# Ordering of the query-rotation reads across the Activation, DVE and Pool engines in the latent attention phase, with full-partition rotation on Pool

A Trainium2 kernel in raw Bass, reviewed for correctness before it was run.

## The reference

~~~python
import numpy as np
import jax
import jax.numpy as jnp
def _softmax(x, axis=-1):
    return jax.nn.softmax(x, axis=axis)
def _gelu(x):
    return jax.nn.gelu(x, approximate=True)
def _silu(x):
    return jax.nn.silu(x)
def _sigmoid(x):
    return jax.nn.sigmoid(x)
def _layernorm(x, axis=-1, eps=1e-05):
    m = jnp.mean(x, axis=axis, keepdims=True)
    v = jnp.var(x, axis=axis, keepdims=True)
    return (x - m) / jnp.sqrt(v + eps)
def _scatter_add(tgt, idx, src, axis=0):
    return tgt.at[idx].add(src)
def _segment_sum(src, seg, n):
    return jax.ops.segment_sum(src, seg, n)
kernel_name = 'mk_seq_postln_d2_jaxref_r8_d08b66'
def setup_inputs(seed: int=0):
    np.random.seed(seed)
    _w = jnp.asarray
    def _L0_attn_setup():
        import jax, jax.numpy as jnp
        import numpy as np
        EPS = 1e-15
        HEAD_DIM = 32
        PAD_VAL = 1.0
        key = jax.random.key(seed)
        k1, k2, k3, k4 = jax.random.split(key, 4)
        B, N, C = (2, 512, 256)
        s = 1.0 / np.sqrt(C).astype(np.float32)
        x = jax.random.normal(k1, (B, N, C), jnp.float32)
        w_qkv = jax.random.normal(k2, (3 * C, C), jnp.float32) * s
        w_proj = jax.random.normal(k3, (C, C), jnp.float32) * s
        b_proj = jax.random.normal(k4, (C,), jnp.float32) * 0.01
        return {'x': x, 'w_qkv': w_qkv, 'w_proj': w_proj, 'b_proj': b_proj}
    _L0_attn_in = _L0_attn_setup()
    def _L0_ffn_setup():
        import jax, jax.numpy as jnp
        import numpy as np
        TOP_K = 4
        NUM_EXPERTS = 16
        key = jax.random.key(seed)
        ks = jax.random.split(key, 6)
        B, S, H, I, E = (2, 128, 256, 224, NUM_EXPERTS)
        return {'x': jax.random.normal(ks[0], (B, S, H), dtype=jnp.float32), 'router_w': jax.random.normal(ks[1], (E, H), dtype=jnp.float32) * 0.02, 'expert_bias': jnp.zeros((E,), dtype=jnp.float32), 'gate_proj': jax.random.normal(ks[2], (E, H, I), dtype=jnp.float32) * 0.02, 'up_proj': jax.random.normal(ks[3], (E, H, I), dtype=jnp.float32) * 0.02, 'down_proj': jax.random.normal(ks[4], (E, I, H), dtype=jnp.float32) * 0.02}
    _L0_ffn_in = _L0_ffn_setup()
    def _L1_attn_setup():
        import jax, jax.numpy as jnp
        import numpy as np
        B, S, E, H = (2, 256, 256, 16)
        NOPE, ROPE, VD = (128, 64, 128)
        QH = NOPE + ROPE
        LORA = 64
        ROPE_THETA = 10000.0
        EPS = 1e-06
        def _rope(xp, cos, sin):
            d2 = xp.shape[-1] // 2
            x1, x2 = (xp[..., :d2], xp[..., d2:])
            return jnp.concatenate([x1 * cos - x2 * sin, x2 * cos + x1 * sin], axis=-1)
        key = jax.random.key(seed)
        ks = jax.random.split(key, 5)
        sd = lambda n: 1.0 / np.sqrt(n)
        return {'x': jax.random.normal(ks[0], (B, S, E), jnp.float32), 'wq': jax.random.normal(ks[1], (E, H * QH), jnp.float32) * sd(E), 'wkv_a': jax.random.normal(ks[2], (E, LORA + ROPE), jnp.float32) * sd(E), 'wkv_b': jax.random.normal(ks[3], (LORA, H * (NOPE + VD)), jnp.float32) * sd(LORA), 'wo': jax.random.normal(ks[4], (H * VD, E), jnp.float32) * sd(H * VD), 'kv_norm_scale': jnp.ones((LORA,), jnp.float32)}
    _L1_attn_in = _L1_attn_setup()
    def _L1_ffn_setup():
        import jax, jax.numpy as jnp
        import numpy as np
        DIM = 256
        HID = 704
        ZERO_POINT = 128.0
        def _qlinear(x, wq, scale):
            W = (wq.astype(jnp.float32) - ZERO_POINT) * scale[:, None]
            return jnp.einsum('bsd,hd->bsh', x, W)
        key = jax.random.key(seed)
        ks = jax.random.split(key, 7)
        B, S = (4, 256)
        sg = jax.random.uniform(ks[1], (HID,)) * (0.02 / np.sqrt(DIM)) + 0.0001
        su = jax.random.uniform(ks[3], (HID,)) * (0.02 / np.sqrt(DIM)) + 0.0001
        sd = jax.random.uniform(ks[5], (DIM,)) * (0.02 / np.sqrt(HID)) + 0.0001
        return {'x': jax.random.normal(ks[0], (B, S, DIM), dtype=jnp.float32), 'wq_gate': jax.random.randint(ks[2], (HID, DIM), 0, 32, dtype=jnp.int32), 's_gate': sg, 'wq_up': jax.random.randint(ks[4], (HID, DIM), 0, 32, dtype=jnp.int32), 's_up': su, 'wq_down': jax.random.randint(ks[6], (DIM, HID), 0, 32, dtype=jnp.int32), 's_down': sd}
    _L1_ffn_in = _L1_ffn_setup()
    _d = {'L0_attn_x': _L0_attn_in['x'], 'L0_attn_w_qkv': _L0_attn_in['w_qkv'], 'L0_attn_w_proj': _L0_attn_in['w_proj'], 'L0_attn_b_proj': _L0_attn_in['b_proj'], 'L0_ffn_router_w': _L0_ffn_in['router_w'], 'L0_ffn_expert_bias': _L0_ffn_in['expert_bias'], 'L0_ffn_gate_proj': _L0_ffn_in['gate_proj'], 'L0_ffn_up_proj': _L0_ffn_in['up_proj'], 'L0_ffn_down_proj': _L0_ffn_in['down_proj'], 'L1_attn_wq': _L1_attn_in['wq'], 'L1_attn_wkv_a': _L1_attn_in['wkv_a'], 'L1_attn_wkv_b': _L1_attn_in['wkv_b'], 'L1_attn_wo': _L1_attn_in['wo'], 'L1_attn_kv_norm_scale': _L1_attn_in['kv_norm_scale'], 'L1_ffn_wq_gate': _L1_ffn_in['wq_gate'], 'L1_ffn_s_gate': _L1_ffn_in['s_gate'], 'L1_ffn_wq_up': _L1_ffn_in['wq_up'], 'L1_ffn_s_up': _L1_ffn_in['s_up'], 'L1_ffn_wq_down': _L1_ffn_in['wq_down'], 'L1_ffn_s_down': _L1_ffn_in['s_down']}
    _x0 = _d['L0_attn_x']
    _d['L0_attn_x'] = jax.random.normal(jax.random.fold_in(jax.random.key(seed), 1), (2, 1024, 256), dtype=_x0.dtype)
    del _x0
    return _d
def reference(L0_attn_x, L0_attn_w_qkv, L0_attn_w_proj, L0_attn_b_proj, L0_ffn_router_w, L0_ffn_expert_bias, L0_ffn_gate_proj, L0_ffn_up_proj, L0_ffn_down_proj, L1_attn_wq, L1_attn_wkv_a, L1_attn_wkv_b, L1_attn_wo, L1_attn_kv_norm_scale, L1_ffn_wq_gate, L1_ffn_s_gate, L1_ffn_wq_up, L1_ffn_s_up, L1_ffn_wq_down, L1_ffn_s_down):
    def _L0_attn_ref(x, w_qkv, w_proj, b_proj):
        import jax, jax.numpy as jnp
        import numpy as np
        EPS = 1e-15
        HEAD_DIM = 32
        PAD_VAL = 1.0
        B, N, C = x.shape
        d = HEAD_DIM
        h = C // d
        qkv = (x @ w_qkv.T).reshape(B, N, 3, C)
        q, k, v = (qkv[:, :, 0], qkv[:, :, 1], qkv[:, :, 2])
        def to_heads(t):
            return t.reshape(B, N, h, d).transpose(0, 2, 3, 1)
        q = jax.nn.relu(to_heads(q))
        k = jax.nn.relu(to_heads(k))
        v = to_heads(v)
        v_pad = jnp.pad(v, ((0, 0), (0, 0), (0, 1), (0, 0)), constant_values=PAD_VAL)
        vk = jnp.einsum('bhen,bhdn->bhed', v_pad, k)
        out = jnp.einsum('bhed,bhdn->bhen', vk, q)
        out = out[:, :, :-1] / (out[:, :, -1:] + EPS)
        out = out.reshape(B, C, N).transpose(0, 2, 1)
        return out @ w_proj.T + b_proj
    def _L0_ffn_ref(x, router_w, expert_bias, gate_proj, up_proj, down_proj):
        import jax, jax.numpy as jnp
        import numpy as np
        TOP_K = 4
        NUM_EXPERTS = 16
        logits = jnp.einsum('bsh,eh->bse', x, router_w) + expert_bias
        scores = jax.nn.softmax(logits, axis=-1)
        top_w, top_idx = jax.lax.top_k(scores, TOP_K)
        top_w = top_w / jnp.sum(top_w, axis=-1, keepdims=True)
        g = jnp.einsum('bsh,khe->bske', x, gate_proj)
        u = jnp.einsum('bsh,khe->bske', x, up_proj)
        act = jax.nn.silu(g) * u
        out = jnp.einsum('bske,keh->bskh', act, down_proj)
        sel = jnp.take_along_axis(out, top_idx[..., None], axis=2)
        return jnp.sum(sel * top_w[..., None], axis=2)
    def _L1_attn_ref(x, wq, wkv_a, wkv_b, wo, kv_norm_scale):
        import jax, jax.numpy as jnp
        import numpy as np
        B, S, E, H = (2, 256, 256, 16)
        NOPE, ROPE, VD = (128, 64, 128)
        QH = NOPE + ROPE
        LORA = 64
        ROPE_THETA = 10000.0
        EPS = 1e-06
        def _rope(xp, cos, sin):
            d2 = xp.shape[-1] // 2
            x1, x2 = (xp[..., :d2], xp[..., d2:])
            return jnp.concatenate([x1 * cos - x2 * sin, x2 * cos + x1 * sin], axis=-1)
        b, s, _ = x.shape
        q = (x @ wq).reshape(b, s, H, QH).transpose(0, 2, 1, 3)
        q_nope, q_pe = (q[..., :NOPE], q[..., NOPE:])
        kva = x @ wkv_a
        ckv, k_pe = (kva[..., :LORA], kva[..., LORA:])
        ckv = ckv * jax.lax.rsqrt(jnp.mean(ckv * ckv, axis=-1, keepdims=True) + EPS)
        ckv = ckv * kv_norm_scale
        kv = (ckv @ wkv_b).reshape(b, s, H, NOPE + VD).transpose(0, 2, 1, 3)
        k_nope, v = (kv[..., :NOPE], kv[..., NOPE:])
        pos = jnp.arange(s, dtype=jnp.float32)
        inv = 1.0 / ROPE_THETA ** (jnp.arange(0, ROPE, 2, dtype=jnp.float32) / ROPE)
        ang = pos[:, None] * inv
        cos, sin = (jnp.cos(ang), jnp.sin(ang))
        q_pe = _rope(q_pe, cos, sin)
        k_pe = _rope(k_pe[:, None, :, :], cos, sin)
        qs = jnp.concatenate([q_nope, q_pe], axis=-1)
        ks_ = jnp.concatenate([k_nope, jnp.broadcast_to(k_pe, (b, H, s, ROPE))], axis=-1)
        scale = QH ** (-0.5)
        scores = jnp.einsum('bhqd,bhkd->bhqk', qs, ks_) * scale
        causal = jnp.tril(jnp.ones((s, s), dtype=bool))
        scores = jnp.where(causal, scores, jnp.finfo(scores.dtype).min)
        attn = jax.nn.softmax(scores, axis=-1)
        out = jnp.einsum('bhqk,bhkd->bhqd', attn, v)
        out = out.transpose(0, 2, 1, 3).reshape(b, s, H * VD)
        return out @ wo
    def _L1_ffn_ref(x, wq_gate, s_gate, wq_up, s_up, wq_down, s_down):
        import jax, jax.numpy as jnp
        import numpy as np
        DIM = 256
        HID = 704
        ZERO_POINT = 128.0
        def _qlinear(x, wq, scale):
            W = (wq.astype(jnp.float32) - ZERO_POINT) * scale[:, None]
            return jnp.einsum('bsd,hd->bsh', x, W)
        gate = _qlinear(x, wq_gate, s_gate)
        gate = jax.nn.silu(gate)
        up = _qlinear(x, wq_up, s_up)
        return _qlinear(gate * up, wq_down, s_down)
    x = L0_attn_x
    x = _layernorm(x + _L0_attn_ref(x, L0_attn_w_qkv, L0_attn_w_proj, L0_attn_b_proj), axis=-1)
    x = _layernorm(x + _L0_ffn_ref(x, L0_ffn_router_w, L0_ffn_expert_bias, L0_ffn_gate_proj, L0_ffn_up_proj, L0_ffn_down_proj), axis=-1)
    x = _layernorm(x + _L1_attn_ref(x, L1_attn_wq, L1_attn_wkv_a, L1_attn_wkv_b, L1_attn_wo, L1_attn_kv_norm_scale), axis=-1)
    x = _layernorm(x + _L1_ffn_ref(x, L1_ffn_wq_gate, L1_ffn_s_gate, L1_ffn_wq_up, L1_ffn_s_up, L1_ffn_wq_down, L1_ffn_s_down), axis=-1)
    return x
_drawn_inputs = setup_inputs
def setup_inputs(seed=0):
    import zlib
    import numpy as np
    out = dict(_drawn_inputs(seed))
    spreads = {'L0_ffn_expert_bias': (0.0, 0.8), 'L1_attn_kv_norm_scale': (1.0, 0.2)}
    factors = {'L0_attn_b_proj': 4.906,
     'L0_ffn_router_w': 8.0,
     'L0_ffn_gate_proj': 7.002,
     'L0_ffn_up_proj': 6.913,
     'L0_ffn_down_proj': 6.912,
     'L1_ffn_s_gate': 8.0,
     'L1_ffn_s_up': 8.0,
     'L1_ffn_s_down': 8.0}
    for name, (base, spread) in spreads.items():
        noise = np.random.default_rng([zlib.crc32(name.encode()), seed]).standard_normal(out[name].shape)
        drawn = base * np.exp(spread * noise) if base else spread * noise
        out[name] = jnp.asarray(drawn.astype(out[name].dtype))
    for name, factor in factors.items():
        out[name] = (out[name] * factor).astype(out[name].dtype)
    return out
~~~

## The kernel before

This version failed with a data race:

~~~text
PsumBankConflict: PSUM bank conflict (core 0): Activation READ(all_bank) and the earlier DVE READ(all_bank) both use PSUM bank 6, partitions 96-127, and nothing orders them: the earlier instruction is DVE instruction #548 and engine Activation is only synchronized with DVE instructions through #547. Two engines may not access one 2048-byte PSUM bank within the same 32-partition quadrant at the same time, reads included and whether or not their bytes overlap (here partitions 0-127 on DVE and 96-127 on Activation): the bank is one single-ported RAM per partition and the hardware does not arbitrate. On trn2 the NEFF runs to completion and NRT reports TRAINIUM_NC_ERROR_TYPE_PSUM_COLLISION (NRT_EXEC_COMPLETED_WITH_ERR, code 1004), a colliding read can return corrupted data and a colliding Activation or DVE write is mostly dropped; measured for every pairing of a PE write, an Activation read or write and a DVE read or write in one block, clean across quadrants and across banks. Order the two with a semaphore wait, or put them on different banks. (neuron-cc's scheduler fences such pairs, in a pass concourse does not run; Tile serializes the accesses to each PSUM bank.)
Prior Instruction I-8148 : DVE TensorTensor wait:S[att0_q_mm]>=1 out=[dt.float32@all_xT_set:[[4096, 128], [1, 512]]] in=[dt.float32@all_bank_set+3072:[[4096, 128], [1, 512]], dt.float32@sequence_cst_turned_set:[[2048, 128], [1, 512]]] op=AluOpType.mult  update:S[att0_raw_sb]++1
[cut]
~~~

Parts that the change does not touch are left out, as marked.

~~~python
from contextlib import ExitStack
import numpy as np
import concourse.bass as bass
from concourse import mybir
F32 = mybir.dt.float32
F32R = mybir.dt.float32r
BF16 = mybir.dt.bfloat16
I32 = mybir.dt.int32
U32 = mybir.dt.uint32
ALU = mybir.AluOpType
ACT = mybir.ActivationFunctionType
AX_X = mybir.AxisListType.X
P = 128
B, S, C = 2, 1024, 256
T = B * S
NT = T // P
KC = C // P
WIDE = 512
NCH = T // WIDE
EPS_LN = 1e-5
EPS_DEN = 1e-15
HD = 32
E, TOPK, I = 16, 4, 224
IH = I // 2
SLOT_TILES = T * TOPK // P + E - 1
WIDTH_HOT = 86
FAR = 2048
H, NOPE, ROPE, VD, LORA = 16, 128, 64, 128, 64
QH = NOPE + ROPE
SCALE = QH ** -0.5
EPS_RMS = 1e-6
QT = S // P
PAIRS = H // 2
MASKED = -1e30
HID = 704
ZERO_POINT = 128.0
HT = [(n * P, min(P, HID - n * P)) for n in range((HID + P - 1) // P)]
# ... lines 38 to 75 left out
class Memory:
# ... lines 77 to 85 left out
    def sb(self, name, shape, dt=F32):
        return self.stack.enter_context(self.nc.sbuf_tensor(f"{self.name}_{name}", shape, dt))
    def ps(self, name, shape, dt=F32):
        return self.stack.enter_context(self.nc.psum_tensor(f"{self.name}_{name}", shape, dt))
    def sem(self, name):
        self.sems.append(self.nc.alloc_semaphore(f"{self.name}_{name}"))
# ... lines 92 to 100 left out
def phase_linear_attention(nc, bank, cst_tile, table_in, cst, bf, x_tok, xT, z, x_in, xT_in, wqkvT_in, wprojT_in,
                           bproj_in, w_gu, weights_loaded, logit_ps, gate_in, up_in, zero, sums, power, x_rows, router_w,
                           router_b, router_loaded, routerT_in, bias_in, zeroed, rows_stored):
    LATE = 5
    PASSES = ((0, 0), (1, 0), (0, 1))
    PER = P // HD
    NUM = P + PER
    with Memory(nc, "lin") as m:
# ... lines 109 to 128 left out
        W_PARTS = (slice(C, 3 * C), slice(0, C))
        CT = WIDE // P
# ... lines 131 to 140 left out
        with nc.Block() as block:
            @block.sync
            def _(sp):
# ... lines 144 to 146 left out
                for tile, cols in cst_tile:
                    sp.dma_start(tile[:], table_in[:, cols]).then_inc(loaded_cst, 16)
                sp.dma_start(x_tok[:], x_in.rearrange("(t p) c -> p t c", p=P)).then_inc(loaded_x, 16)
                sp.dma_start(bproj[:], bproj_in.partition_broadcast(P)).then_inc(loaded_x, 16)
# ... lines 151 to 180 left out
            def _(pe):
                for ch in range(NCH):
# ... lines 183 to 198 left out
                    for g in range(KC):
                        if ch:
                            pe.wait_ge(q_sb, KC * (ch - 1) + g + 1)
                        for n, (xs, ws) in enumerate(PASSES):
                            for k in range(KC):
                                mm = nc.tensor.matmul(q_ps[g], w_hl[:, ws, k, g * P:(g + 1) * P], x_hl[:, ch % 2, xs, k, :],
                                                      start=n == 0 and k == 0, stop=n == len(PASSES) - 1 and k == KC - 1)
                        mm.then_inc(q_mm, 1)
                pe.wait_ge(k_sb, NT)
                pe.wait_ge(v_sb, NT)
# ... lines 209 to 270 left out
            def _(act):
                for n, cols in enumerate(W_PARTS):
                    act.dma_start(wqkvT[:, :, cols], wqkvT_in.rearrange("(k p) n -> p k n", p=P)[:, :, cols]).then_inc(
                        loaded_w[n], 16)
                act.dma_start(wprojT[:], wprojT_in.rearrange("(k p) n -> p k n", p=P)).then_inc(loaded_wp, 16)
# ... lines 276 to 278 left out
                def x_high(ch):
                    act.wait_ge(loaded_xT[ch], 16)
                    if ch >= 2:
                        act.wait_ge(q_mm, KC * (ch - 1))
                    nc.scalar.copy(x_hl[:, ch % 2, 0], xT[:, :, ch * WIDE:(ch + 1) * WIDE]).then_inc(x_hi_sb, 1)
                w_high(0)
                w_high(1)
                for ch in range(NCH):
# ... lines 287 to 292 left out
                    for g in range(KC):
                        act.wait_ge(q_mm, KC * ch + g + 1)
                        nc.scalar.activation(qT[:, g, ch * WIDE:(ch + 1) * WIDE], q_ps[g], ACT.Relu).then_inc(q_sb, 1)
                def copy_x(g):
# ... lines 297 to 309 left out
            def _(dve):
# ... lines 311 to 335 left out
                for n in range(B * KC):
                    dve.wait_ge(vk_mm, n + 1)
                    mask = cst["headmask"]
                    nc.vector.tensor_tensor(vk[:, n, 0:P], vk_ps[n % 2][:, 0:P], mask, ALU.mult).then_inc(vk_sb, 1)
                    nc.vector.tensor_scalar(vk[:, n, P:NUM], mask.rearrange("p (h d) -> p h d", d=HD)[:, :, 0],
                                            vk_ps[n % 2][:, P:P + 1], None, ALU.mult).then_inc(vk_sb, 1)
                dve.wait_ge(xb_sb, 1)
                for i in range(NT + 2):
                    if i < NT:
# ... lines 345 to 352 left out
                        nc.vector.tensor_tensor(a_tok[:, i % 2],
                                                nd_ps[i % 2][:, :, 0:P].rearrange("p g (h d) -> p g h d", d=HD),
                                                rec[:, i % 2].unsqueeze(3).to_broadcast([P, KC, PER, HD]),
                                                ALU.mult).then_inc(a_sb, 1)
                    if i >= 2:
                        t = i - 2
# ... lines 359 to 366 left out
class LayerNorm:
# ... lines 368 to 391 left out
    def normalise(self, engine, g):
        engine.wait_ge(self.rstd_sb, g + 1)
        for i in self.tiles(g):
            engine.tensor_scalar(self.x[:, self.first + i, :], self.z[:, self.first + i, :], self.meanvar[:, i, 0:1],
                                 self.rstd[:, i:i + 1], ALU.subtract, ALU.mult).then_inc(self.x_sb, 1)
def phase_route(nc, bank, cst, xT, logit_ps, bias, router_loaded, slot_row, slot_far, slot_w, tile_expert, wqk, wo,
                wqk_rows, vo, wqk_stored, wqT_in, wq_in, wkvbT_in, wo_in, w_down, weights_loaded, down_in):
    N = NT * E
    ST = SLOT_TILES
    with Memory(nc, "route") as m:
# ... lines 402 to 446 left out
        HALF = (ST + 1) // 2
        ends = m.sb("ends", [1, HALF, E])
        n_ends = m.sb("n_ends", [1, ST])
        HG = 2
# ... lines 451 to 466 left out
        with nc.Block() as block:
# ... lines 468 to 575 left out
            def _(dve):
# ... lines 577 to 669 left out
                for n in range(NT * TOPK):
# ... lines 671 to 678 left out
                    v.scalar_tensor_tensor(is_hi[:, n % 4],
                                           cst["iota"][:, 0:WIDTH_HOT].unsqueeze(1).to_broadcast([P, 3, WIDTH_HOT]),
                                           hi[:, n:n + 1], held[:, :, t, k].unsqueeze(2).to_broadcast([P, 3, WIDTH_HOT]),
                                           ALU.is_equal, ALU.mult).then_inc(hot_sb, 1)
                dve.wait_ge(slot_mm, NT * TOPK)
                slots = slot_ps.rearrange("p (a s) -> p a s", a=3)[:, :, 0:ST]
# ... lines 685 to 695 left out
def phase_experts(nc, bank, cst, w_gu, w_down, weights_loaded, weights_need, zeroed, rows_stored, x_rows, sums,
                  slot_row, slot_far, slot_w, tile_expert):
    AHEAD = 3
    with Memory(nc, "moe") as m:
# ... lines 700 to 714 left out
        ST = SLOT_TILES
        FIRST = 4
        ROUND = 12
        LAST = FIRST + (ST - FIRST) // ROUND * ROUND
# ... lines 719 to 733 left out
        with nc.Block() as block:
# ... lines 735 to 851 left out
            def _(dve):
                def multiply(u, r):
# ... lines 854 to 856 left out
                    nc.vector.scalar_tensor_tensor(hid[:, s, :], gu_ps[s][:, I:2 * I], slot_w[:, bass.ds(u * 2 + r, 1)],
                                                   gate[:, s, :], ALU.mult, ALU.mult).then_inc(hid_sb, 1)
                def copy_hid(u, r):
                    s = r % 2
# ... lines 861 to 869 left out
class Latent:
    GT = 4
    G = QT // GT
    def __init__(self, nc, m, bank, cst, power, xT, x_hl, k_hl, v_hl, w_raw, w_hl, first_loaded, wkva_in, scale_in,
# ... lines 874 to 880 left out
        self.scale = m.sb("scale", [P, LORA])
        self.raw = m.sb("raw", [P, QT, P])
        self.square = m.sb("square", [P, QT, LORA])
        self.meansq = m.sb("meansq", [P, QT])
# ... lines 885 to 934 left out
    def finish_rows(self, dve):
        v, step = self.nc.vector, Count(self.step_sb, dve)
        self.step = step
        half = ROPE // 2
        raw, rows = self.raw, self.rows
        for g in range(self.G):
            dve.wait_ge(self.raw_mm, g + 1)
            v.tensor_copy(raw[:, g * self.GT:(g + 1) * self.GT, :], self.raw_ps[g].rearrange("p (t n) -> p t n", n=P)
                          ).then_inc(self.raw_sb, 1)
        dve.wait_ge(self.raw_sb, self.G)
        step.up(v.tensor_tensor(self.square[:], raw[:, :, 0:LORA], raw[:, :, 0:LORA], ALU.mult))
        seq = lambda n: self.cst[n].rearrange("p (t x) -> p t x", x=ROPE)
        own = raw[:, :, LORA:P]
        step.settle()
        step.up(v.tensor_reduce(self.sumsq[:], self.square[:], AX_X, ALU.add))
        step.settle()
        v.tensor_scalar(self.meansq[:], self.sumsq[:], 1.0 / LORA, EPS_RMS, ALU.mult, ALU.add).then_inc(self.meansq_sb, 1)
        step.up(v.tensor_tensor(self.by_cos[:], own, seq("cos"), ALU.mult))
        for h in range(2):
            step.up(v.tensor_tensor(self.by_sin[:, :, h * half:(h + 1) * half], own[:, :, (1 - h) * half:(2 - h) * half],
                                    seq("sin")[:, :, h * half:(h + 1) * half], ALU.mult))
        step.settle()
        step.up(v.tensor_tensor(rows[:, :, LORA:P], self.by_cos[:], self.by_sin[:], ALU.add))
        dve.wait_ge(self.rrms_sb, 1)
        dve.wait_ge(self.loaded, 32)
        step.up(v.tensor_tensor(self.unit[:], raw[:, :, 0:LORA], self.rrms[:].unsqueeze(2).to_broadcast([P, QT, LORA]),
                                ALU.mult))
        step.settle()
        v.tensor_tensor(rows[:, :, 0:LORA], self.unit[:], self.scale[:].unsqueeze(1).to_broadcast([P, QT, LORA]),
                        ALU.mult).then_inc(self.rows_sb, 2)
        dve.wait_ge(self.rows_sb, 2)
        v_hl = self.v_hl
# ... lines 967 to 981 left out
def phase_collect(nc, bank, cst, power, sums, z, x_tok, xT, latent_of, cst_turned, turned_in, turned_loaded):
    with Memory(nc, "collect") as m:
        odd = m.sb("odd", [P, NT, C])
        GT = 4
        G = NT // GT
# ... lines 987 to 990 left out
        OWN = S // WIDE
# ... lines 992 to 1053 left out
def phase_attention(nc, name, bank, cst_turned, turned_loaded, bf, xT, x_hl, wqk_rows, w_raw, w_hl, k_hl, v_hl, oT, last_den):
    NB, BW = 4, 2 * P
    AHEAD = 2
    CHUNKS = S // WIDE
    QC = 2 * CHUNKS
    cos, sin = cst_turned[:, 0], cst_turned[:, 1]
    groups = [(i, jj) for i in range(NB) for jj in range(i + 1)]
    NG = len(groups)
    first_of = [groups.index((i, 0)) for i in range(NB)]
    last_of = [groups.index((i, i)) for i in range(NB)]
    STEPS = PAIRS * NG
# ... lines 1065 to 1071 left out
    NP = len(pieces)
    block_needs = [1 + max(y for y in range(NP) if pieces[y][0] // 2 == i) for i in range(NB)]
    NEXT_PIECES = [0, 0, 1, 2, 3, 3, 3, 3, 3, 3]
    OWN_PIECES = [2, 1] + [0] * (NG - 2)
    FIRST_PIECES = [3, 3, 2] + [0] * (NG - 3)
    EARLY = NP - sum(FIRST_PIECES)
    DIVIDE_AT = {2: 0, 4: 1, 7: 2, 1: 3}
    def aside(n, x):
        left = NP - sum(FIRST_PIECES if n == 0 else OWN_PIECES)
        own = FIRST_PIECES if n == 0 else OWN_PIECES
        out = [("query", n + 1, x)] if n + 1 < PAIRS and x < QC else []
        out += [("piece", n, left + sum(own[:x]) + a) for a in range(own[x])]
        if n + 1 < PAIRS:
            out += [("piece", n + 1, sum(NEXT_PIECES[:x]) + a) for a in range(NEXT_PIECES[x])]
        return out
    opening = [("query", 0, k) for k in range(QC)] + [("piece", 0, y) for y in range(EARLY)]
    order = opening + [item for n in range(PAIRS) for x in range(NG) for item in aside(n, x)]
    place = {item: a for a, item in enumerate(order)}
    def at(u):
        n, x = divmod(u, NG)
        return (n, x) + groups[x]
    def width(u):
        _, _, i, jj = at(u)
        return WIDE + (BW if i == jj else WIDE)
    with Memory(nc, name) as m:
        raw = xT[:, 0, 0:2 * WIDE].rearrange("p (s m) -> p s m", s=2)
        swapped = xT[:, 1, 0:2 * WIDE].rearrange("p (s m) -> p s m", s=2)
        q_hl = [m.sb(f"q_hl{s}", [P, 2, 2, S], F32R) for s in range(2)]
        peak = m.sb("peak", [P, 2, 2, NB, 2, 2])
        whole = m.sb("whole", [P, 2, NB, 2, 2])
        minus = m.sb("minus", [P, NB, WIDE], BF16)
        prob = m.sb("prob", [P, 2, 2 * WIDE])
        prob_hi = m.sb("prob_hi", [P, 3, 2 * WIDE], F32R)
        prob_lo = m.sb("prob_lo", [P, 3, 2 * WIDE], F32R)
        den = m.sb("den", [P, 2, BW])
        rden = m.sb("rden", [P, 2, P])
        (w_loaded, w_hi_sb, w_sb, q_mm, raw_sb, swap_sb, sin_sb, rot_sb, q_hi_sb, q_lo_sb, max_mm, peak_sb, whole_sb,
         minus_sb, s_mm, prob_sb, hi_sb, lo_sb, pv_mm, sums_sb, rden_sb, o_sb) = (m.sem(n) for n in (
             "w_loaded", "w_hi_sb", "w_sb", "q_mm", "raw_sb", "swap_sb", "sin_sb", "rot_sb", "q_hi_sb", "q_lo_sb",
             "max_mm", "peak_sb", "whole_sb", "minus_sb", "s_mm", "prob_sb", "hi_sb", "lo_sb", "pv_mm", "sums_sb",
             "rden_sb", "o_sb"))
        s_ps = [bank[:, 2 * s:2 * s + 2, :].rearrange("p a n -> p (a n)") for s in range(2)]
        pv_ps = [bank[:, n, :] for n in (4, 5)]
        aside_ps = [bank[:, n, :] for n in (6, 7)]
        def bank_of(item):
            return aside_ps[place[item] % 2]
        def chunk(k):
            return k % 2, k // 2
        with nc.Block() as block:
            @block.sync
            def _(sp):
                for n in range(1, PAIRS):
                    if n >= 2:
                        sp.wait_ge(w_sb, n - 1)
                    sp.dma_start(w_raw[:], wqk_rows[n]).then_inc(w_loaded, 16)
            @block.tensor
            def _(pe):
                def bank_free(item):
                    a = place[item]
                    if a < 2:
                        return
                    kind, n, v = order[a - 2]
                    if kind == "query":
                        pe.wait_ge(raw_sb, n * QC + v + 1)
                        pe.wait_ge(swap_sb, n * QC + v + 1)
                    else:
                        pe.wait_ge(peak_sb, n * NP + v + 1)
                def query(item):
                    _, n, k = item
                    h, c = chunk(k)
                    bank_free(item)
                    if n:
                        pe.wait_ge(w_sb, n)
                    i = 0
                    for xs, ws in ((0, 0), (0, 1), (1, 0)):
                        for kc in range(KC):
                            mm = nc.tensor.matmul(bank_of(item), w_hl[:, ws, kc, h * P:(h + 1) * P],
                                                  x_hl[:, xs, kc, c * WIDE:(c + 1) * WIDE],
                                                  start=i == 0, stop=i == 3 * KC - 1)
                            i += 1
                    mm.then_inc(q_mm, 1)
                def piece(item):
                    _, n, y = item
                    t, h, _, k0, w, diagonal = pieces[y]
                    bank_free(item)
                    pe.wait_ge(q_hi_sb, n * QC + t // 4 * 2 + h + 1)
                    ps = bank_of(item)
                    mm = nc.tensor.matmul(ps[:, 0:w], q_hl[n % 2][:, 0, h, t * P:(t + 1) * P],
                                          k_hl[:, 0, k0:k0 + w], start=True, stop=not diagonal)
# ... lines 1161 to 1163 left out
                def scores(u, half):
                    n, x, i, jj = at(u)
                    j = 2 * jj + half
                    if half == 0:
                        pe.wait_ge(q_lo_sb, n * QC + (2 if i < NB // 2 else QC))
                        pe.wait_ge(minus_sb, n * NB + i + 1)
                        if u >= 2:
# ... lines 1171 to 1185 left out
                def values(u, half):
# ... lines 1187 to 1189 left out
                    if half == 0:
                        pe.wait_ge(lo_sb, u + 1)
                        if jj == 0 and e >= 2:
                            pe.wait_ge(sums_sb, e - 1)
                    q0 = P if j == 2 * i + 1 else 0
                    w = BW - q0
                    out = pv_ps[e % 2].rearrange("p (h m) -> p h m", h=2)[:, :, q0:BW]
                    for g, (vs, part) in enumerate(((0, prob_hi), (1, prob_hi), (0, prob_lo))):
                        mm = nc.tensor.matmul(out, v_hl[:, vs, j, :],
                                              part[:, u % 3, half * WIDE:half * WIDE + 2 * w].rearrange(
                                                  "p (h m) -> p h m", h=2),
                                              start=j == 0 and g == 0, stop=j == 2 * i + 1 and g == 2)
                    if half:
                        mm.then_inc(pv_mm, 1)
                def beside(item):
                    (query if item[0] == "query" else piece)(item)
                for k in range(QC):
                    query(("query", 0, k))
                for y in range(8):
                    piece(("piece", 0, y))
# ... lines 1210 to 1215 left out
                for u in range(STEPS):
                    n, x, _, _ = at(u)
                    beside_it = aside(n, x)
                    ahead = u + AHEAD < STEPS
                    if ahead:
                        scores(u + AHEAD, 0)
                    for item in beside_it[0:1]:
                        beside(item)
                    if ahead:
                        scores(u + AHEAD, 1)
                    for item in beside_it[1:2]:
                        beside(item)
                    values(u, 0)
                    for item in beside_it[2:3]:
                        beside(item)
                    values(u, 1)
                    for item in beside_it[3:]:
                        beside(item)
            @block.scalar
            def _(act):
                def swap(n, k):
                    c = n * QC + k
                    ps = bank_of(("query", n, k))
                    act.wait_ge(q_mm, c + 1)
                    if c >= 2:
                        act.wait_ge(rot_sb, c - 1)
                    nc.scalar.copy(swapped[LORA:LORA + 32, c % 2], ps[LORA + 32:P])
                    nc.scalar.copy(swapped[LORA + 32:P, c % 2], ps[LORA:LORA + 32]).then_inc(swap_sb, 1)
                def q_high(n, k):
                    c = n * QC + k
                    h, half = chunk(k)
                    if n >= 2 and k == 0:
                        act.wait_ge(s_mm, (n - 1) * NG)
                    act.wait_ge(rot_sb, c + 1)
                    nc.scalar.copy(q_hl[n % 2][:, 0, h, half * WIDE:(half + 1) * WIDE], raw[:, c % 2]).then_inc(q_hi_sb, 1)
                def probs(u):
                    w = width(u)
                    act.wait_ge(s_mm, u + 1)
                    if u >= 2:
                        act.wait_ge(lo_sb, u - 1)
                    nc.scalar.activation(prob[:, u % 2, 0:w], s_ps[u % 2][:, 0:w], ACT.Exp, scale=SCALE).then_inc(prob_sb, 1)
                def highs(u):
                    w = width(u)
                    act.wait_ge(prob_sb, u + 1)
                    if u >= 3:
                        act.wait_ge(pv_mm, u - 2)
                    nc.scalar.copy(prob_hi[:, u % 3, 0:w], prob[:, u % 2, 0:w]).then_inc(hi_sb, 1)
                def sums(n, i):
                    e = n * NB + i
                    act.wait_ge(pv_mm, n * NG + last_of[i] + 1)
                    if e >= 2:
                        act.wait_ge(rden_sb, 2 * (e - 1))
                    for h in range(2):
                        half, cols = slice(h * LORA, (h + 1) * LORA), slice(h * BW, (h + 1) * BW)
                        own = last_den[half, :] if e == PAIRS * NB - 1 else den[half, e % 2, :]
                        nc.scalar.copy(own, pv_ps[e % 2][LORA:P, cols])
                        done = nc.scalar.copy(oT[half, n, i * BW:(i + 1) * BW], pv_ps[e % 2][0:LORA, cols])
                    done.then_inc(sums_sb, 1)
                swap(0, 0)
                swap(0, 1)
                for k in range(QC):
                    q_high(0, k)
                    if k + 2 < QC:
                        swap(0, k + 2)
                probs(0)
                highs(0)
                probs(1)
                highs(1)
                for u in range(STEPS):
                    n, x, _, _ = at(u)
                    made = n + 1 < PAIRS and x < QC
                    if made:
                        swap(n + 1, x)
                    if u + AHEAD < STEPS:
                        probs(u + AHEAD)
                        highs(u + AHEAD)
                    if made:
                        q_high(n + 1, x)
                    if x in last_of:
                        sums(n, last_of.index(x))
            @block.gpsimd
            def _(pool):
                def rotate(n, k):
                    c = n * QC + k
                    own = swapped[LORA:P, c % 2]
                    cols = slice(chunk(k)[1] * WIDE, (chunk(k)[1] + 1) * WIDE)
                    pool.wait_ge(swap_sb, c + 1)
                    nc.gpsimd.tensor_tensor(own, own, sin[LORA:P, cols], ALU.mult).then_inc(sin_sb, 1)
                    pool.wait_ge(raw_sb, c + 1)
                    pool.wait_ge(sin_sb, c + 1)
                    nc.gpsimd.tensor_tensor(raw[LORA:P, c % 2], raw[LORA:P, c % 2], own, ALU.add).then_inc(rot_sb, 1)
                def q_low(n, k):
                    c = n * QC + k
                    h, half = chunk(k)
                    own = q_hl[n % 2][:, :, h, half * WIDE:(half + 1) * WIDE]
                    pool.wait_ge(q_hi_sb, c + 1)
                    nc.gpsimd.tensor_tensor(own[:, 1], raw[:, c % 2], own[:, 0].bitcast(F32), ALU.subtract
                                            ).then_inc(q_lo_sb, 1)
                def low(u):
                    w = width(u)
                    pool.wait_ge(hi_sb, u + 1)
                    nc.gpsimd.tensor_tensor(prob_lo[:, u % 3, 0:w], prob[:, u % 2, 0:w],
                                            prob_hi[:, u % 3, 0:w].bitcast(F32), ALU.subtract).then_inc(lo_sb, 1)
                pool.wait_ge(turned_loaded, 16)
                rotate(0, 0)
                for k in range(QC):
                    if k + 1 < QC:
                        rotate(0, k + 1)
                    q_low(0, k)
                low(0)
                low(1)
                for u in range(STEPS):
                    n, x, _, _ = at(u)
                    if n + 1 < PAIRS:
                        if 1 <= x <= QC:
                            q_low(n + 1, x - 1)
                        if x < QC:
                            rotate(n + 1, x)
                    if u + AHEAD < STEPS:
                        low(u + AHEAD)
            @block.vector
            def _(dve):
                def weights_high(n):
                    dve.wait_ge(w_loaded, 16 * n)
                    dve.wait_ge(q_mm, n * QC)
                    nc.vector.tensor_copy(w_hl[:, 0], w_raw[:]).then_inc(w_hi_sb, 1)
                def weights_low(n):
                    dve.wait_ge(w_hi_sb, n)
                    nc.vector.tensor_tensor(w_hl[:, 1], w_raw[:], w_hl[:, 0].bitcast(F32), ALU.subtract).then_inc(w_sb, 1)
                def by_cos(n, k):
                    c = n * QC + k
                    cols = slice(chunk(k)[1] * WIDE, (chunk(k)[1] + 1) * WIDE)
                    dve.wait_ge(q_mm, c + 1)
                    if c >= 2:
                        dve.wait_ge(q_lo_sb, c - 1)
                    nc.vector.tensor_tensor(raw[:, c % 2], bank_of(("query", n, k)), cos[:, cols], ALU.mult
                                            ).then_inc(raw_sb, 1)
                def peaks(n, y):
                    t, h, part, _, w, _ = pieces[y]
                    dve.wait_ge(max_mm, n * NP + y + 1)
                    nc.vector.tensor_reduce(peak[:, n % 2, part, t // 2, h, t % 2:t % 2 + 1], bank_of(("piece", n, y))[:, 0:w],
                                            AX_X, ALU.max).then_inc(peak_sb, 1)
                def spread(n, i):
                    top = peak[:, n % 2, 0, i]
                    dve.wait_ge(peak_sb, n * NP + block_needs[i])
                    if i >= NB // 2:
                        top = whole[:, n % 2, i]
                        nc.vector.tensor_tensor(top, peak[:, n % 2, 0, i], peak[:, n % 2, 1, i], ALU.max).then_inc(whole_sb, 1)
                        dve.wait_ge(whole_sb, n * (NB // 2) + i - NB // 2 + 1)
                    if n:
                        dve.wait_ge(s_mm, (n - 1) * NG + last_of[i] + 1)
                    nc.vector.scalar_tensor_tensor(minus[:, i, :].rearrange("p (a m) -> p a m", m=P),
                                                   bf["ident"].unsqueeze(1).to_broadcast([P, 4, P]), -1.0,
                                                   top.rearrange("p h t -> p (h t)").unsqueeze(2).to_broadcast([P, 4, P]),
                                                   ALU.mult, ALU.mult).then_inc(minus_sb, 1)
                def divide(n, i):
                    e = n * NB + i
                    dve.wait_ge(sums_sb, e + 1)
                    for half in range(2):
                        if e:
                            dve.wait_ge(o_sb, 2 * (e - 1) + half + 1)
                        nc.vector.reciprocal(rden[:, half, :], den[:, e % 2, half * P:(half + 1) * P]).then_inc(rden_sb, 1)
                    for half in range(2):
                        own = oT[:, n, i * BW + half * P:i * BW + (half + 1) * P]
                        dve.wait_ge(rden_sb, 2 * e + half + 1)
                        nc.vector.tensor_tensor(own, own, rden[:, half, :], ALU.mult).then_inc(o_sb, 1)
                def beside(item):
                    kind, n, v = item
                    if kind == "query":
                        by_cos(n, v)
                    else:
                        peaks(n, v)
                        if v + 1 in block_needs:
                            spread(n, block_needs.index(v + 1))
                dve.wait_ge(turned_loaded, 16)
                for item in opening:
                    beside(item)
                weights_high(1)
                weights_low(1)
                for u in range(STEPS):
                    n, x, _, _ = at(u)
                    for item in aside(n, x):
                        beside(item)
                    if x in DIVIDE_AT:
                        i = DIVIDE_AT[x]
                        if i < NB - 1:
                            divide(n, i)
                        elif n:
                            divide(n - 1, i)
                    if x == 5 and n + 2 < PAIRS:
                        weights_high(n + 2)
                    if x == 6 and n + 2 < PAIRS:
                        weights_low(n + 2)
def phase_output(nc, name, bank, cst, power, x_tok, oT, last_den, vo, b, latent_of=None, x_hl=None, quantised=None):
    with Memory(nc, name) as m:
        z = x_tok
        norm = LayerNorm(nc, m, z, x_tok, power, b * QT, QT, 2)
        y_mm, z_sb, x_mm, hi_sb, lo_sb = (m.sem(n) for n in ("y_mm", "z_sb", "x_mm", "hi_sb", "lo_sb"))
        GT = 4
        units = [(g, k) for g in range(NT // GT) for k in range(KC)] if x_hl is not None else []
        early = len(units) // B
        x_ps = [bank[:, 4 + n, :] for n in range(4)]
        latent = latent_of(m, b + 1) if latent_of else None
        y_ps = [bank[:, n, 0:C] for n in range(4)]
        o_hl = m.sb("o_hl", [P, 2, 2, PAIRS, P], F32R)
        o_hi_sb, o_lo_sb = m.sem("o_hi_sb"), m.sem("o_lo_sb")
        rden = m.sb("rden", [P, 2, P])
        rden_sb, divided = m.sem("rden_sb"), m.sem("divided")
        LATE = 2
        PASSES = ((0, 0), (0, 1), (1, 0))
        with nc.Block() as block:
# ... lines 1427 to 1433 left out
            def _(pe):
# ... lines 1435 to 1449 left out
                for t in range(QT):
                    if latent and t == 3:
                        latent.turn(pe)
                    if t >= 4:
                        pe.wait_ge(z_sb, t - 3)
                    pe.wait_ge(o_hi_sb, t + 1)
                    for i, (os, vs) in enumerate(PASSES):
                        if os:
                            pe.wait_ge(o_lo_sb, t + 1)
                        for n in range(PAIRS):
                            mm = nc.tensor.matmul(y_ps[t % 4], o_hl[:, t % 2, os, n, :], vo[:, vs, n, :],
                                                  start=i == 0 and n == 0, stop=i == len(PASSES) - 1 and n == PAIRS - 1)
                    mm.then_inc(y_mm, 1)
                for n in range(early, len(units)):
                    turn(n)
            @block.scalar
            def _(act):
# ... lines 1467 to 1482 left out
                for t in range(2, QT):
                    o_high(t)
                    if latent and t == 3:
                        latent.key_highs(act)
                for n in range(early, len(units)):
# ... lines 1488 to 1506 left out
            def _(dve):
# ... lines 1508 to 1513 left out
                for n in range(LATE):
                    own = oT[:, PAIRS - 1, S - (LATE - n) * P:S - (LATE - n - 1) * P]
                    nc.vector.reciprocal(rden[:, n % 2, :], last_den[:, n * P:(n + 1) * P]).then_inc(rden_sb, 1)
                    dve.wait_ge(rden_sb, n + 1)
                    nc.vector.tensor_tensor(own, own, rden[:, n % 2, :], ALU.mult).then_inc(divided, 1)
                if latent:
                    latent.finish_rows(dve)
                for n in range(early):
                    low(n)
                for t in range(QT):
                    if latent and t == 4:
                        latent.key_rest(dve)
                    if latent and t == 2:
                        latent.weights(dve)
                    if latent and t in (5, 6):
                        latent.input_rest(dve, t - 5)
                    dve.wait_ge(y_mm, t + 1)
                    nc.vector.tensor_tensor(z[:, b * QT + t, :], y_ps[t % 4], x_tok[:, b * QT + t, :],
                                            ALU.add).then_inc(z_sb, 1)
                    if quantised and t == 3:
                        quantised.shift(nc, dve)
                    if t % 2:
# ... lines 1536 to 1577 left out
def phase_feed_forward(nc, bank, x_hl, x_tok, power, quantised, out):
    NHT = len(HT)
    with Memory(nc, "ffn") as m:
# ... lines 1581 to 1592 left out
        CT = WIDE // P
        FIRST_DOWN = 2
        norm_at = {ch * NHT + FIRST_DOWN + 2 * (i + 1): (ch - 1) * CT // 2 + i for ch in range(1, NCH) for i in range(CT // 2)}
        with nc.Block() as block:
# ... lines 1597 to 1604 left out
            def _(pe):
# ... lines 1606 to 1617 left out
                def down_of(t):
# ... lines 1619 to 1621 left out
                    for part in range(2):
                        for n, (h0, hw) in enumerate(HT):
                            if t % CT == 0:
                                pe.wait_ge(lo_sb if part else hi_sb, ch * NHT + n + 1)
                            mm = nc.tensor.matmul(bank[:, 4 + t % 4, 0:C], hid_hl[:, part, ch % 2, n, i * P:(i + 1) * P],
                                                  down[:, n, :], start=part == 0 and n == 0,
                                                  stop=part == 1 and n == NHT - 1)
                    mm.then_inc(y_mm, 1)
                pe.wait_ge(quantised.w_sb, 4)
# ... lines 1631 to 1675 left out
            def _(dve):
                def sum_of(t):
                    dve.wait_ge(y_mm, t + 1)
                    nc.vector.tensor_tensor(scaled[:, t % 2, :], bank[:, 4 + t % 4, 0:C], s_down[:],
                                            ALU.mult).then_inc(scaled_sb, 1)
                    dve.wait_ge(scaled_sb, t + 1)
                    nc.vector.tensor_tensor(z[:, t, :], scaled[:, t % 2, :], x_tok[:, t, :], ALU.add).then_inc(z_sb, 1)
# ... lines 1683 to 1688 left out
                for ch in range(NCH):
                    for n, (h0, hw) in enumerate(HT):
# ... lines 1691 to 1694 left out
                        nc.vector.scalar_tensor_tensor(hid[0:hw, x % 2, :], bank[0:hw, 2 * (x % 2) + 1, :],
                                                       s_up[0:hw, n:n + 1], gate[0:hw, x % 2, :], ALU.mult,
                                                       ALU.mult).then_inc(hid_sb, 1)
                        if ch and 0 <= n - FIRST_DOWN < CT:
                            sum_of((ch - 1) * CT + n - FIRST_DOWN)
# ... lines 1700 to 1702 left out
def program(nc, x, xT_in, wqkvT, wprojT, bproj, routerT, rbias, gate, up, down, wqT, wq, wkva, wkvbT, wo, kvscale,
            gateT, s_gate, upT, s_up, downT, s_down, table, turned_in, out):
    x_rows = nc.dram_tensor("x_rows", (T, C), F32).ap()
    wqk_rows = nc.dram_tensor("wqk_rows", (PAIRS, P, KC, 2 * P), F32).ap()
    sums = [nc.dram_tensor(f"sums{s}", (FAR + P, C), F32).ap() for s in range(2)]
# ... lines 1708 to 1771 left out
def kernel(**a):
# ... lines 1773 to 1787 left out
    for name, v in ins.items():
        v = np.ascontiguousarray(v)
        arrays[f"in_{name}"] = v
        aps.append(nc.dram_tensor(f"in_{name}", v.shape, mybir.dt.from_np(v.dtype), kind="ExternalInput").ap())
    out = nc.dram_tensor("out_x", (T, C), F32, kind="ExternalOutput").ap()
# ... lines 1793 to 1796 left out
~~~

## The change

The rotary step of each query chunk has Activation copy the swapped rope halves out of a PSUM bank while DVE multiplies the same bank by the cosine table. The change makes DVE start its multiply only once Activation's copies are done, so the matmul engine needs only DVE's semaphore before it reuses the bank. Pool clears the swap buffer once and then rotates all 128 partitions, leaving the latent half unchanged. In the trips over the steps, DVE takes a score-peak reduction before each query multiply, so that Activation's copy has time to finish.

~~~diff
--- before.py
+++ after.py
@@ -1109,8 +1109,9 @@
          minus_sb, s_mm, prob_sb, hi_sb, lo_sb, pv_mm, sums_sb, rden_sb, o_sb) = (m.sem(n) for n in (
              "w_loaded", "w_hi_sb", "w_sb", "q_mm", "raw_sb", "swap_sb", "sin_sb", "rot_sb", "q_hi_sb", "q_lo_sb",
              "max_mm", "peak_sb", "whole_sb", "minus_sb", "s_mm", "prob_sb", "hi_sb", "lo_sb", "pv_mm", "sums_sb",
              "rden_sb", "o_sb"))
+        clear_sb = m.sem("clear_sb")
         s_ps = [bank[:, 2 * s:2 * s + 2, :].rearrange("p a n -> p (a n)") for s in range(2)]
         pv_ps = [bank[:, n, :] for n in (4, 5)]
         aside_ps = [bank[:, n, :] for n in (6, 7)]
         def bank_of(item):
@@ -1132,9 +1133,8 @@
                         return
                     kind, n, v = order[a - 2]
                     if kind == "query":
                         pe.wait_ge(raw_sb, n * QC + v + 1)
-                        pe.wait_ge(swap_sb, n * QC + v + 1)
                     else:
                         pe.wait_ge(peak_sb, n * NP + v + 1)
                 def query(item):
                     _, n, k = item
@@ -1270,8 +1270,9 @@
                         own = last_den[half, :] if e == PAIRS * NB - 1 else den[half, e % 2, :]
                         nc.scalar.copy(own, pv_ps[e % 2][LORA:P, cols])
                         done = nc.scalar.copy(oT[half, n, i * BW:(i + 1) * BW], pv_ps[e % 2][0:LORA, cols])
                     done.then_inc(sums_sb, 1)
+                act.wait_ge(clear_sb, 1)
                 swap(0, 0)
                 swap(0, 1)
                 for k in range(QC):
                     q_high(0, k)
@@ -1296,15 +1297,15 @@
             @block.gpsimd
             def _(pool):
                 def rotate(n, k):
                     c = n * QC + k
-                    own = swapped[LORA:P, c % 2]
+                    own = swapped[:, c % 2]
                     cols = slice(chunk(k)[1] * WIDE, (chunk(k)[1] + 1) * WIDE)
                     pool.wait_ge(swap_sb, c + 1)
-                    nc.gpsimd.tensor_tensor(own, own, sin[LORA:P, cols], ALU.mult).then_inc(sin_sb, 1)
+                    nc.gpsimd.tensor_tensor(own, own, sin[:, cols], ALU.mult).then_inc(sin_sb, 1)
                     pool.wait_ge(raw_sb, c + 1)
                     pool.wait_ge(sin_sb, c + 1)
-                    nc.gpsimd.tensor_tensor(raw[LORA:P, c % 2], raw[LORA:P, c % 2], own, ALU.add).then_inc(rot_sb, 1)
+                    nc.gpsimd.tensor_tensor(raw[:, c % 2], raw[:, c % 2], own, ALU.add).then_inc(rot_sb, 1)
                 def q_low(n, k):
                     c = n * QC + k
                     h, half = chunk(k)
                     own = q_hl[n % 2][:, :, h, half * WIDE:(half + 1) * WIDE]
@@ -1315,8 +1316,9 @@
                     w = width(u)
                     pool.wait_ge(hi_sb, u + 1)
                     nc.gpsimd.tensor_tensor(prob_lo[:, u % 3, 0:w], prob[:, u % 2, 0:w],
                                             prob_hi[:, u % 3, 0:w].bitcast(F32), ALU.subtract).then_inc(lo_sb, 1)
+                nc.gpsimd.memset(swapped, 0.0).then_inc(clear_sb, 1)
                 pool.wait_ge(turned_loaded, 16)
                 rotate(0, 0)
                 for k in range(QC):
                     if k + 1 < QC:
@@ -1344,9 +1346,9 @@
                     nc.vector.tensor_tensor(w_hl[:, 1], w_raw[:], w_hl[:, 0].bitcast(F32), ALU.subtract).then_inc(w_sb, 1)
                 def by_cos(n, k):
                     c = n * QC + k
                     cols = slice(chunk(k)[1] * WIDE, (chunk(k)[1] + 1) * WIDE)
-                    dve.wait_ge(q_mm, c + 1)
+                    dve.wait_ge(swap_sb, c + 1)
                     if c >= 2:
                         dve.wait_ge(q_lo_sb, c - 1)
                     nc.vector.tensor_tensor(raw[:, c % 2], bank_of(("query", n, k)), cos[:, cols], ALU.mult
                                             ).then_inc(raw_sb, 1)
@@ -1393,9 +1395,12 @@
                 weights_high(1)
                 weights_low(1)
                 for u in range(STEPS):
                     n, x, _, _ = at(u)
-                    for item in aside(n, x):
+                    items = aside(n, x)
+                    if items and items[0][0] == "query":
+                        items[0:2] = items[1::-1]
+                    for item in items:
                         beside(item)
                     if x in DIVIDE_AT:
                         i = DIVIDE_AT[x]
                         if i < NB - 1:
~~~

## The check

The check is the build for the chip, then a run in the instruction-level simulator with its race detector on. The run must end, and the outputs must be finite and agree with the reference within bounds. The ways it can end:

A. it passes
B. a data race: two accesses to the same memory (SBUF, PSUM or DRAM) that nothing orders, a PSUM bank conflict among them
C. a semaphore race: a wait that different increments can meet, or an increment or clear that is not ordered with a wait and can change what the wait sees
D. deadlock or hang: instructions wait on each other for ever, whether the build finds the cycle, the simulator stops, or the run times out
E. NaN or inf turns up in an output or on the way
F. wrong values: finite, but they differ from the reference by more than the check allows
G. a read of memory that was never written or still holds another tile's data, or an access out of bounds
H. the build refuses the kernel: no space, an operand or instruction that the hardware rules do not allow, or a check of the builder such as low-precision accumulation
I. the chip stops the program with an error

## The review, before the run

**Aside banks 6 and 7.** The failing pair was `swap` on Activation and `by_cos` on DVE, both reading `bank_of(("query", n, k))`.
- `by_cos` now has `dve.wait_ge(swap_sb, c + 1)`. Only the second copy in `swap` increments `swap_sb`, but ScalarE is strict FIFO, so this covers both copies. `sums` relies on the same pattern.
- PE lost its `swap_sb` wait. It still waits `raw_sb`, which follows `swap_sb` through DVE, so the next matmul into the bank comes after all three reads.
- Neighbouring items use opposite banks through `place[item] % 2`. DVE reducing item a+1 while Activation copies item a therefore touches different banks.

**DVE reorder.** `items[0:2] = items[1::-1]` acts on a fresh list from `aside`, and a one-item list would survive it. Pieces keep their relative order, and so do queries, so the `peak_sb` and `raw_sb` counts still name the right items.
- PE issues query a and piece a+1 needing only items a-2 and a-1, which DVE consumed in an earlier trip. Item a+2 needs a, and DVE does a before a+2.
- At x=2 for n>=1 the leading piece is `(n+1, 0)`. It needs `q_high(n+1, 0)`, issued at x=0, not the query of this trip.
- At x=1 the leading piece 23 also runs `spread(n, 3)`. That waits for `s_mm` at n*NG, and PE issued those scores before pair n began.

**Deadlock.**
- DVE trip u now needs `swap` at the head of Activation trip u. That needs Activation trip u-1: `q_high` for x-1 (rotated from DVE trip u-1), and `sums` on values of trip u-1.
- `sums(n,1)` at x=2 needs the divide of (n-1,3) at DVE x=1. `sums(n,0)` needs the divide of (n-1,2) at x=7.
- `swap(c)` needs `rot_sb` c-1, and `by_cos(c)` needs `q_lo_sb` c-1. Both come from chunk c-2.
- In the opening, Pool runs `q_low(0,0)` before `rotate(0,2)`, as `by_cos(0,2)` requires. No cycle was found.

**Swap buffer.** Pool's memset increments `clear_sb`, Activation waits for 1, then `swap(0,0)` increments `swap_sb`, and Pool waits for that. Pool's first read of partitions 0-63 is therefore ordered after the memset. Later multiplies follow `sin_sb` and `rot_sb` of chunk c-2. The wider write of `raw` is read by `q_high` after `rot_sb` and by `q_low` after `q_hi_sb`; `by_cos` rewrites it after `q_lo_sb`.

**Memset against the previous phase.** It has no wait. PE likewise reads `x_hl` and `w_hl` for pair 0 with no wait, so the design already depends on a barrier between blocks. The old code already overwrote all of `raw` in the same columns of `xT`, so batch 0's `xT` was no longer live.

**Values.** Partitions 0-63 become 0 times sine, then `raw` + 0, which leaves `raw` unchanged provided the sine rows are finite. `cos` already covered all 128 partitions, and the phase waits for a single count of 16 on `turned_loaded`, so one load probably fills the whole table.

**Other buffers.** `prob`, `prob_hi`, `den`, `rden`, `minus` and `q_hl` keep their waits. Banks 4 and 5 are read only by Activation, and no DVE instruction in this phase reads the score banks. Operand shapes agree at [128, 512].

**Least trust.** `sin[:, cols]` on partitions 0-63 is read for the first time here, and its fill lies in omitted lines. Code after the old failure point was also not reached in that run.

Chances: A 83%, B 6%, C 1%, D 3%, E 1%, F 2%, G 2%, H 2%, I 0%.

Forecast: A

## The result

The version passed the check. It also gave the right result on a Trainium2 chip.

## Why

The earlier failure names the pair. The DVE TensorTensor waits on `att0_q_mm` >= 1 and reads `all_bank` at offset 3072. Since 3072 / 512 = 6, and `by_cos` waited for `c + 1`, this is `by_cos(0, 0)` on bank 6. The Activation read on partitions 96-127 matches `ps[LORA + 32:P]`, the first copy in `swap`. Each had waited for `q_mm`, and neither for the other.

**The query bank.** The line `dve.wait_ge(swap_sb, c + 1)` puts the two readers in a chain. `swap` runs once per chunk in chunk order, so `swap_sb` at `c + 1` means chunk c is copied. Only the second copy increments, but ScalarE's queue is strict FIFO, as the Trainium skill's "PSUM — Partial Sum Buffer" page says. PE now waits only for `raw_sb`. That is enough because `raw_sb` comes from the DVE instruction that waited for `swap_sb`. Waiting for `c` instead of `c + 1` would have left the two readers of chunk c unordered again. Dropping PE's `swap_sb` wait without the new DVE wait would have let a matmul write the bank during Activation's copy. Neither was run.

**The reordered DVE items.** `place[item] % 2` puts query a and piece a+1 in different banks, so DVE can reduce a+1 while Activation copies a. PE needs only items a-2 and a-1 to be free before it writes a and a+1. Both were consumed before this trip.

The order would have locked up if the leading piece had needed this trip's query. DVE would then have stood in `peaks`, with `by_cos` behind it in its code. PE's `piece` would have waited for `q_hi_sb`, which needs `rot_sb`, which needs `raw_sb` from that same `by_cos`. For n >= 1, the leading piece at x=0 or x=1 belongs to pair n. At x=2 and x=3 it is piece 0 or 1 of pair n+1. The list `pieces` is not printed, so the text alone closes neither x=2 nor x=3; the passing run does.

**The opening.** DVE's `by_cos(0, 2)` needs `swap_sb` at 3 and `q_lo_sb` at 1. Activation reaches `swap(0, 2)` after `q_high(0, 0)`, and Pool runs `q_low(0, 0)` before `rotate(0, 2)`. None of these waits points to a later chunk.

**The swap buffer.** `swap` writes only partitions 64-127, while `rotate` now reads all 128. `nc.gpsimd.memset(swapped, 0.0)` fills the rest, and `act.wait_ge(clear_sb, 1)` keeps Activation's copies behind it. Without the memset, partitions 0-63 would still hold older `xT` data, and unless the sine rows there are zero, its product with sine would change the latent part of the query. Without the wait, the memset could race with the copies or erase them. Neither was run. The zeros survive every chunk, because zero times a finite sine is zero and `swap` writes only partitions 64-127.

**`raw`.** The wider add writes all partitions after `raw_sb`. `q_high` reads after `rot_sb`, `q_low` reads after `q_hi_sb`, and the next `by_cos` in the slot waits for `q_lo_sb`. No reader falls between the multiply and the add.

**Not settled by the text.** The contents of the sine table on partitions 0-63 and the last earlier use of `xT[0:64, 1, 0:1024]` lie in code that is not printed. The right output shows that the table rows were harmless and that no later step needed the cleared data. No run shows what the DVE reorder gains in time.

## On a chip

A simulator pass leaves open whether the bank sharing is clean on silicon. By the Trainium skill's "PSUM — Partial Sum Buffer" page, two engines on one bank and quadrant at once raise an error while the run still goes to its end, and reads can be corrupted. The version was also run on a Trainium2 chip and gave the right result there; its speed is not shown.

## The review in hindsight

The forecast was right. The deciding step was "PE lost its `swap_sb` wait. It still waits `raw_sb`, which follows `swap_sb` through DVE". It showed that the removed wait was covered and not lost. The count of `swap_sb` and the opposite banks from `place[item] % 2` closed the rest of the conflict.

Two steps were thinner than they read. "The old code already overwrote all of `raw` in the same columns of `xT`" speaks of `xT[:, 0]`. The memset newly overwrites partitions 0-63 of `xT[:, 1]`, which the old code left alone, so that point was an inference.

In the reorder, the review treated x=1 and x=2 for n >= 1, but not x=3, where the leading piece is `(n+1, 1)`. The `q_hi_sb` need of that piece, and of `(n+1, 0)` at x=2, depends on `pieces`, which is not printed.

## What to carry to other kernels

When two engines read one PSUM bank, order the readers as well as the writer: a bank conflict was reported here for two reads. Before a wait is removed from the next writer, check that one reader waits for the other's read of the same chunk, that the writer waits for that last reader, and that each increment sits on its engine's last reading instruction, or on a later compute instruction or drain of that engine. When one engine's work order is changed, follow each moved item back to what it needs, and make sure none of it now stands behind that item. When an operation is widened to more partitions, find who fills the added ones and what orders that fill before the first read.
